# A change to a kernel

A Trainium2 kernel in raw Bass. Each change is traced through the code before it is run; then its result is given, and at the end why.

## The inputs

From the reference program:

~~~python
kernel_name = 'mk_vit_tower_d1_tok_img1024_r4_df9e49'
~~~

The reference program's inputs, by name, type and shape:

~~~text
x: float32 [64, 3, 224, 224]
L0_tok_W: float32 [256, 768]
L0_tok_b: float32 [256]
L0_attn_log_A: float32 [256]
L0_attn_W_B: float32 [256, 256]
L0_attn_b_B: float32 [256]
L0_attn_W_C: float32 [256, 256]
L0_attn_b_C: float32 [256]
L0_attn_W_D: float32 [256, 256]
L0_attn_b_D: float32 [256]
L0_attn_log_dt: float32 [1]
L0_ffn_in_proj_w: float32 [768, 256]
L0_ffn_in_proj_b: float32 [768]
L0_ffn_out_proj_w: float32 [256, 256]
L0_ffn_out_proj_b: float32 [256]
L0_ffn_ln1_g: float32 [256]
L0_ffn_ln1_b: float32 [256]
L0_ffn_ln2_g: float32 [256]
L0_ffn_ln2_b: float32 [256]
L0_ffn_wg: float32 [256, 8]
L0_ffn_w1: float32 [8, 256, 1024]
L0_ffn_b1: float32 [8, 1024]
L0_ffn_w2: float32 [8, 1024, 256]
L0_ffn_b2: float32 [8, 256]
~~~

## The kernel

This version passes the check below. Parts that the changes do not touch are left out, as marked.

~~~python
import concourse.bass as bass
from concourse import mybir
from contextlib import ExitStack
F32 = mybir.dt.float32
F32R = mybir.dt.float32r
BF16 = mybir.dt.bfloat16
I32 = mybir.dt.int32
ALU = mybir.AluOpType
ACT = mybir.ActivationFunctionType
AX_X = mybir.AxisListType.X
P = 128
L, N = 64, 196
S = L * N
D = 256
FT = D // P
# ... lines 16 to 23 left out
G = 2 * P
NG = S // G
# ... lines 26 to 28 left out
FOLD = 6
# ... lines 30 to 33 left out
W_B = W_TOK + KT * D
W_C = W_B + FT * D
W_D = W_C + FT * D
W_QKV = W_D + FT * D
W_OUT = W_QKV + FT * 3 * D
WCOLS = W_OUT + FT * D
class At:
    def __init__(self, t, c, u=2):
        self.t, self.c, self.u = t, c, u
    def back(self, s):
        return At(self.t, self.c - s, self.u)
    def n(self):
        return self.c if isinstance(self.t, int) else self.t * self.u + self.c
    def slot(self, r):
        return self.c % r
    def turn(self, r):
        return self.c // r if isinstance(self.t, int) else self.t * (self.u // r) + self.c // r
    def valid(self, count):
        return not isinstance(self.t, int) or 0 <= self.c < count
def wait(eng, sem, value, most=None):
    if isinstance(value, int):
        if most is not None:
            value = min(value, most)
        if value <= 0:
            return
    eng.wait_ge(sem, value)
def apart(eng, passed):
    eng.sem_inc(passed, 1)
def run(eng, step, first, last, lo, hi, u=2):
    for c in range(first, lo):
        step(At(0, c, u))
    with eng.Fori(0, (hi - lo) // u) as t:
        for c in range(u):
            step(At(t, lo + c, u))
    for c in range(hi, last):
        step(At(0, c, u))
def build(nc, xt, w_tok, b_tok, log_a, w_b, b_b, w_c, b_c, w_d, b_d, log_dt, w_in, b_qk, b_v, w_o, b_o,
# ... lines 71 to 74 left out
    with ExitStack() as ctx:
        def sb(name, shape, dt=F32, c=ctx):
            return c.enter_context(nc.sbuf_tensor(name, shape, dt))
        def sem(name):
            return ctx.enter_context(nc.semaphore(name))
# ... lines 80 to 89 left out
        decay = sb("decay", [P, FT, G + N])
# ... lines 91 to 93 left out
        before = sb("before", [P, P], BF16)
# ... lines 95 to 109 left out
        xf = sb("xf", [P, 2, KT * G], F32, patches)
        x_loaded = [sem(f"x_loaded{i}") for i in range(2)]
        with ExitStack() as pre:
# ... lines 113 to 125 left out
            weights = ((W_TOK, w_tok), (W_B, w_b), (W_C, w_c), (W_D, w_d), (W_QKV, w_in), (W_OUT, w_o))
# ... lines 127 to 139 left out
            def _(act):
# ... lines 141 to 145 left out
                for i, (off, src) in enumerate(weights):
                    part = slice(off, off + src.shape[1])
                    act.wait_ge(w_loaded[i], 16)
                    nc.scalar.activation(wh[:, part], wf[:, part], ACT.Copy).then_inc(hi_done, 1)
# ... lines 150 to 170 left out
                    last = nc.tensor.matmul(ps_bo[:], bvb[:, t, :], wf[:, W_OUT + t * D:W_OUT + (t + 1) * D],
                                            start=(t == 0), stop=(t == FT - 1))
                last.then_inc(bo_done, 1)
            @blk.vector
            def _(dve):
                v = nc.vector
                count = [0]
                def link(ins):
                    count[0] += 1
                    ins.then_inc(own, 1)
                    dve.wait_ge(own, count[0])
                v.memset(mhalf[:], -0.5)
                v.memset(c_eps[:], EPS)
                v.memset(one_row[:], 1.0)
                v.memset(ones_b[:], 1.0)
                v.memset(oh_acc[:], 0.0)
                v.memset(fill[:, 0:OFF_S], 0.0)
                v.memset(fill[:, OFF_S:ROW], FAR)
                dve.wait_ge(pre_iota, 6)
                link(v.tensor_copy(colf[:], coli[:]))
                link(v.tensor_copy(lcolf[:], lcoli[:]))
                link(v.tensor_copy(partf[:, 0:1], parti[:, 0:1]))
                v.tensor_copy(rank8[:], tmp8[:])
                v.tensor_copy(ebase[:], tmpe[:])
                link(v.tensor_copy(s_tab[:], stabi[:]))
                link(v.tensor_scalar(partf[:, 1:2], partf[:, 0:1], float(L), None, ALU.is_ge))
                link(v.scalar_tensor_tensor(partf[:, 2:3], partf[:, 1:2], -float(L), partf[:, 0:1], ALU.mult, ALU.add))
                v.tensor_scalar(ident[:], colf[:], partf[:, 0:1], None, ALU.is_equal)
                v.tensor_scalar(before[:], colf[:], partf[:, 0:1], None, ALU.is_gt)
                v.tensor_scalar(later_l[:], lcolf[:], partf[:, 2:3], None, ALU.is_gt)
                link(v.tensor_scalar(same_l[:], lcolf[:], partf[:, 2:3], None, ALU.is_equal))
                link(v.tensor_scalar(partf[:, 3:4], partf[:, 1:2], 1.0 - float(L * N), None, ALU.mult))
                link(v.tensor_scalar(s_tab[:], s_tab[:], partf[:, 3:4], None, ALU.add))
                link(v.tensor_scalar(partf[:, 3:4], partf[:, 1:2], -1.0, 1.0, ALU.mult, ALU.add))
                link(v.tensor_scalar(colf[:], colf[:], float(L), None, ALU.is_ge))
                link(v.tensor_scalar(first_n[:], colf[:], partf[:, 3:4], None, ALU.mult))
                link(v.tensor_tensor(first_n[:], first_n[:], same_l[:], ALU.mult))
                for i, (off, src) in enumerate(weights):
                    part = slice(off, off + src.shape[1])
                    dve.wait_ge(hi_done, i + 1)
                    v.tensor_tensor(wl[:, part], wf[:, part], wh[:, part].bitcast(F32), ALU.subtract)
                dve.wait_ge(c_in_sem, 6 * 16)
                link(v.tensor_copy(bvb[:], c_bv.unsqueeze(2).to_broadcast([P, FT, P])))
                v.engine_nop().then_inc(bo_ready, 1)
                dve.wait_ge(dt_col, 2)
                v.tensor_scalar(c_bbdt, c_bb, c_dt, None, ALU.mult)
                v.tensor_scalar(c_a, c_a, c_dt, -1.0, ALU.mult, ALU.mult).then_inc(a_arg, 1)
                dve.wait_ge(act_own, 1)
                link(v.tensor_copy(decay[:], c_a.unsqueeze(2).to_broadcast([P, FT, G + N])))
                link(v.memset(decay[:, :, 0:G + N:N], 0.0))
                dve.wait_ge(rows_in_sem, 8 * 16)
                link(v.tensor_tensor(r_bcd, r_bcd, r_bd, ALU.add))
                dve.wait_ge(bo_done, 1)
                link(v.tensor_tensor(r_bo, r_bo, ps_bo[:], ALU.add))
        def product(out_ps, pairs):
            terms = [(a, b) for (ah, al), (bh, bl) in pairs for a, b in ((ah, bh), (ah, bl), (al, bh))]
            for i, (a, b) in enumerate(terms):
                last = nc.tensor.matmul(out_ps, a, b, start=(i == 0), stop=(i == len(terms) - 1))
            return last
        def both(a, b, *idx):
            return a[idx], b[idx]
        with ExitStack() as pa:
            def pb(name, shape):
                return pa.enter_context(nc.psum_tensor(name, shape, F32))
            xh, xl = sb("xh", [P, 2, KT * G], F32R, pa), sb("xl", [P, 2, KT * G], F32R, pa)
# ... lines 236 to 242 stand in the diff
            h1o = sb("h1o", [P, 2, 2, D], F32, pa)
            x2o = sb("x2o", [P, 2, 2, D], F32, pa)
            stats, st_x = sb("stats_a", [P, 2, 6], F32, pa), sb("stats_x", [P, 2, 6], F32, pa)
            mv, mv_x = sb("mv_a", [P, 2, 2], F32, pa), sb("mv_xa", [P, 2, 2], F32, pa)
            nrm, nrm_x = sb("nrm_a", [P, 3, 2], F32, pa), sb("nrm_x", [P, 3, 2], F32, pa)
            h1b = sb("h1b", [P, 2, 2, D], F32, pa)
            w1s = sb("w1s", [P, FK * D], F32, pa)
            w2s = sb("w2s", [P, FK * D + FK], F32, pa)
            ps_h = [pb(f"ps_h{i}", [P, D]) for i in range(2)]
            ps_t = pb("ps_t", [P, FT * G])
            ps_b = pb("ps_b", [P, FT * G])
            ps_y = [pb(f"ps_y{i}", [P, 2 * D]) for i in range(2)]
            ps_f = pb("ps_f", [P, FT * D])
            ps_fb = pb("ps_fb", [1, D])
            h1_stored = [sem(f"h1_stored{i}") for i in range(2)]
            x2_stored = [sem(f"x2_stored{i}") for i in range(2)]
            x_st, x_mv, x_sd, x_rs, x_nm, x2_done = (sem("a_x2" + s) for s in ("st", "mv", "sd", "rs", "nm", ""))
            sd_done, rs_done, nm_done = (sem("a_" + s) for s in ("sd_done", "rs_done", "nm_done"))
            (x_hi, x_lo, tok_done, h_done, st_done, mv_done, u_done, ut_done, u_hi, u_lo, bu_ps, bu_done,
             scan_done, s_hi, s_lo, y_done, hb_done, h1_done) = (sem("a_" + s) for s in (
                 "x_hi", "x_lo", "tok_done", "h_done", "stats_done", "meanvar_done", "u_done",
                 "uT_done", "u_hi", "u_lo", "bu_ps", "bu_done", "scan_done", "s_hi", "s_lo", "y_done", "hb_done",
                 "h1_done"))
            w1_loaded, w2_loaded, fold_ps, fold_out, fb_ps, fb_out, fb_in = (sem(s) for s in (
                "w1_loaded", "w2_loaded", "fold_ps", "fold_out", "fold_bias_ps", "fold_bias_out",
                "fold_bias_loaded"))
            h1b_done = sem("a_h1b_done")
            blk = pa.enter_context(nc.Block())
            h1_grp, x2_grp = (t.rearrange("(g s p) d -> g p s d", s=2, p=P) for t in (h1_dram, x2_dram))
            @blk.sync
            def _(sp):
                def load(m):
                    wait(sp, x_hi, m.n() - 1)
                    wait(sp, x_lo, m.n() - 1)
                    sp.dma_start(xf[:, m.slot(2), :], xt[m.n()]).then_inc(x_loaded[m.slot(2)], 16)
                def store(m):
                    wait(sp, h1b_done, m.n() + 1)
                    sp.dma_start(h1_grp[m.n()], h1b[:, m.slot(2)]).then_inc(h1_stored[m.slot(2)], 16)
                    wait(sp, x2_done, m.n() * 2 + 2)
                    sp.dma_start(x2_grp[m.n()], x2o[:, m.slot(2)]).then_inc(x2_stored[m.slot(2)], 16)
                sp.dma_start(b12[:], b2c).then_inc(fb_in, 16)
                sp.dma_start(w1s[:], w1t[0]).then_inc(w1_loaded, 16)
                sp.dma_start(w2s[:], w2[0]).then_inc(w2_loaded, 16)
                load(At(0, 2))
                def next_expert(k):
                    if k.slot(FOLD) == 4:
                        wait(sp, fold_ps, k.turn(FOLD) + 1)
                        sp.dma_start(w1s[:], w1t[k.turn(FOLD) + 1]).then_inc(w1_loaded, 16)
                    elif k.slot(FOLD) == 5:
                        wait(sp, fb_ps, k.turn(FOLD) + 1)
                        sp.dma_start(w2s[:], w2[k.turn(FOLD) + 1]).then_inc(w2_loaded, 16)
                def step(k):
                    if k.valid(FOLD * (NE - 1)):
                        next_expert(k)
                    if k.back(-3).valid(NG):
                        load(k.back(-3))
                    if k.back(4).valid(NG):
                        store(k.back(4))
                run(sp, step, 0, NG + 4, 6, 42, FOLD)
                for i in range(2):
                    sp.wait_ge(h1_stored[i], 16 * ((NG + 1 - i) // 2))
                    sp.wait_ge(x2_stored[i], 16 * ((NG + 1 - i) // 2))
            @blk.scalar
            def _(act):
                def split_x(m):
                    p = m.slot(2)
                    wait(act, x_loaded[p], (m.turn(2) + 1) * 16)
                    wait(act, tok_done, m.n() * 2 - 2)
# ... lines 311 to 318 stand in the diff
                    for t in range(FT):
                        nc.scalar.activation(bu[:, m.slot(2), t, :], ps_b[:, t * G:(t + 1) * G], ACT.Identity,
                                             bias=c_bbdt[:, t:t + 1], scale=c_dt).then_inc(bu_done, 1)
                def split_s(m):
                    wait(act, scan_done, m.n() * 2 + 2)
                    wait(act, y_done, m.n() - 1)
                    nc.scalar.activation(sh[:, m.slot(2), :], xs[:, m.slot(2)].rearrange("p t g -> p (t g)"),
                                         ACT.Copy).then_inc(s_hi, 1)
                def dev_h(m, s):
                    wait(act, mv_done, m.n() * 2 + s + 1)
                    nc.scalar.activation(nrm[:, 0, s:s + 1], mv[:, s, 1:2], ACT.Sqrt, bias=c_eps[:]).then_inc(sd_done, 1)
                def norm_u(m, s):
                    p = m.slot(2)
                    wait(act, nm_done, m.n() * 2 + s + 1)
                    wait(act, ut_done, m.n() - 1)
                    nc.scalar.activation(u[:, p, s, :], h[:, p, s, :], ACT.Identity, bias=nrm[:, 2, s:s + 1],
                                         scale=nrm[:, 1, s:s + 1]).then_inc(u_done, 1)
                def dev_x(m):
                    wait(act, x_mv, m.n() * 2 + 2)
                    nc.scalar.activation(nrm_x[:, 0, :], mv_x[:, :, 1], ACT.Sqrt, bias=c_eps[:]).then_inc(x_sd, 1)
                def norm_x(m):
                    p = m.slot(2)
                    wait(act, x_nm, m.n() + 1)
                    wait(act, x2_stored[p], m.turn(2) * 16)
                    for s in range(2):
                        nc.scalar.activation(x2o[:, p, s, :], h1o[:, p, s, :], ACT.Identity, bias=nrm_x[:, 2, s:s + 1],
                                             scale=nrm_x[:, 1, s:s + 1]).then_inc(x2_done, 1)
# ... lines 346 to 355 stand in the diff
                        e = k.turn(FOLD)
                        wait(act, fold_ps, e + 1)
                        nc.scalar.activation(w12[:, bass.ds(e, 1), :].rearrange("p a d -> p (a d)"), ps_f[:],
                                             ACT.Copy).then_inc(fold_out, 1)
                run(act, step, 0, NG + 4, 6, 42, FOLD)
            @blk.gpsimd
            def _(pool):
                def split_x(m):
                    p = m.slot(2)
                    wait(pool, x_hi, m.n() + 1)
                    wait(pool, tok_done, m.n() * 2 - 2)
                    if isinstance(m.t, int) and m.c == 2:
                        pool.wait_ge(x_lo, 2)
                    nc.gpsimd.tensor_tensor(xl[:, p, :], xf[:, p, :], xh[:, p, :].bitcast(F32),
                                            ALU.subtract).then_inc(x_lo, 1)
                def add_bias(m):
                    p = m.slot(2)
                    wait(pool, h_done, m.n() * 2 + 2)
                    wait(pool, h1_done, m.n() - 2)
                    nc.gpsimd.tensor_tensor(hb[:, m.slot(3)], h[:, p], r_bcd.unsqueeze(1).to_broadcast([P, 2, D]),
                                            ALU.add).then_inc(hb_done, 1)
                def add_out(m):
                    p = m.slot(2)
                    wait(pool, h1_done, m.n() + 1)
                    wait(pool, h1_stored[p], m.turn(2) * 16)
# ... lines 381 to 400 stand in the diff
                    wait(dve, bu_done, m.n() * 2 + 1 + t)
                    wait(dve, s_hi, m.n() - 1)
                    wait(dve, scan_done, m.n() * 2 - 1 + t)
                    first = isinstance(m.t, int) and m.c == 0
                    v.tensor_tensor_scan(xs[:, p, t, :], decay[:, t, bass.ds(m.n() * G % N, G)], bu[:, p, t, :],
                                         0.0 if first else xs[:, 1 - p, t, G - 1:G],
                                         ALU.mult, ALU.add).then_inc(scan_done, 1)
                def split_s(m):
                    p = m.slot(2)
                    wait(dve, s_hi, m.n() + 1)
                    wait(dve, y_done, m.n() - 1)
                    v.tensor_tensor(sl[:, p, :], xs[:, p].rearrange("p t g -> p (t g)"), sh[:, p, :].bitcast(F32),
                                    ALU.subtract).then_inc(s_lo, 1)
                def hidden(m, s):
                    p, n = m.slot(2), m.n() * 2 + s + 1
                    if s == 0:
                        wait(dve, hb_done, m.n() - 1)
                    wait(dve, u_done, m.n() * 2 - 2)
                    wait(dve, tok_done, n)
                    v.tensor_tensor(h[:, p, s, :], ps_h[s][:], r_btok, ALU.add).then_inc(h_done, 1)
                def stats_h(m, s):
                    wait(dve, h_done, m.n() * 2 + s + 1)
                    v.bn_stats(stats[:, s, :], h[:, m.slot(2), s, :]).then_inc(st_done, 1)
                def mean_h(m, s):
                    wait(dve, st_done, m.n() * 2 + s + 1)
                    wait(dve, u_done, m.n() * 2 - 2)
                    apart(dve, passed["dve"])
                    v.bn_aggr(mv[:, s, :], stats[:, s, :]).then_inc(mv_done, 1)
                def scale_h(m, s):
                    n = m.n() * 2 + s + 1
                    wait(dve, sd_done, n)
                    wait(dve, u_done, n - 2)
                    v.reciprocal(nrm[:, 1, s:s + 1], nrm[:, 0, s:s + 1]).then_inc(rs_done, 1)
                def shift_h(m, s):
                    wait(dve, rs_done, m.n() * 2 + s + 1)
                    v.scalar_tensor_tensor(nrm[:, 2, s:s + 1], mv[:, s, 0:1], -1.0, nrm[:, 1, s:s + 1], ALU.mult,
                                           ALU.mult).then_inc(nm_done, 1)
                def residual(m):
                    p = m.slot(2)
                    wait(dve, y_done, m.n() + 1)
                    wait(dve, hb_done, m.n() + 1)
                    wait(dve, h1b_done, m.n() - 1)
                    wait(dve, x2_done, m.n() * 2 - 2)
                    v.tensor_tensor(h1o[:, p], ps_y[p][:].rearrange("p (s d) -> p s d", s=2), hb[:, m.slot(3)],
                                    ALU.add).then_inc(h1_done, 1)
                def stats_x(m):
                    wait(dve, h1_done, m.n() + 1)
                    for s in range(2):
                        v.bn_stats(st_x[:, s, :], h1o[:, m.slot(2), s, :]).then_inc(x_st, 1)
                def mean_x(m):
                    wait(dve, x_st, m.n() * 2 + 2)
                    wait(dve, x2_done, m.n() * 2)
                    apart(dve, passed["dve"])
                    for s in range(2):
                        v.bn_aggr(mv_x[:, s, :], st_x[:, s, :]).then_inc(x_mv, 1)
                def scale_x(m):
                    wait(dve, x_sd, m.n() + 1)
                    v.reciprocal(nrm_x[:, 1, :], nrm_x[:, 0, :]).then_inc(x_rs, 1)
                def shift_x(m):
                    wait(dve, x_rs, m.n() + 1)
                    v.scalar_tensor_tensor(nrm_x[:, 2, :], mv_x[:, :, 0], -1.0, nrm_x[:, 1, :], ALU.mult,
                                           ALU.mult).then_inc(x_nm, 1)
                def fold_bias(k):
                    if k.slot(FOLD) == 5 and k.valid(FOLD * NE):
                        e = k.turn(FOLD)
                        wait(dve, fb_ps, e + 1)
                        if isinstance(k.t, int):
                            dve.wait_ge(fb_in, 16)
                        row = b12[0:1, bass.ds(e, 1), :].rearrange("p a d -> p (a d)")
                        v.tensor_tensor(row, ps_fb[:], row, ALU.add).then_inc(fb_out, 1)
                for m in range(2):
                    dve.wait_ge(x_hi, m + 1)
                    v.tensor_tensor(xl[:, m, :], xf[:, m, :], xh[:, m, :].bitcast(F32), ALU.subtract).then_inc(x_lo, 1)
# ... lines 474 to 486 stand in the diff
            @blk.tensor
            def _(pe):
                def tokens(m, s):
                    p = m.slot(2)
                    if s == 0:
                        wait(pe, x_lo, m.n() + 1)
                    wait(pe, h_done, m.n() * 2 + s - 1)
                    last = product(ps_h[s][:],
                                   [(both(xh, xl, slice(None), p, slice(t * G + s * P, t * G + (s + 1) * P)),
                                     both(wh, wl, slice(None), slice(W_TOK + t * D, W_TOK + (t + 1) * D)))
                                    for t in range(KT)])
                    last.then_inc(tok_done, 1)
                def turn_u(m):
                    p = m.slot(2)
                    wait(pe, u_done, m.n() * 2 + 2)
                    wait(pe, u_lo, m.n())
                    for s in range(2):
                        for t in range(FT):
                            last = nc.tensor.transpose(ps_t[:, t * G + s * P:t * G + (s + 1) * P],
# ... lines 506 to 512 stand in the diff
                        last = product(ps_b[:, o * G:(o + 1) * G],
                                       [(both(wh, wl, slice(None), slice(W_B + t * D + o * P, W_B + t * D + (o + 1) * P)),
                                         both(uh, ul, slice(None), p, slice(t * G, (t + 1) * G))) for t in range(FT)])
                    last.then_inc(bu_ps, 1)
                def outputs(m):
                    p = m.slot(2)
                    wait(pe, s_lo, m.n() + 1)
# ... lines 520 to 528 stand in the diff
                    if k.slot(FOLD) == 0:
                        wait(pe, w1_loaded, (e + 1) * 16)
                        wait(pe, w2_loaded, (e + 1) * 16)
                        wait(pe, fold_out, e)
                    if k.slot(FOLD) == 4:
                        wait(pe, fb_out, e)
                        if isinstance(k.t, int):
                            pe.wait_ge(fb_in, 16)
                    if k.slot(FOLD) in (0, 2):
                        for f in range(FK):
                            last = nc.tensor.matmul(ps_f[:, c * D:(c + 1) * D], w1s[:, f * D + c * P:f * D + (c + 1) * P],
                                                    w2s[:, f * D:(f + 1) * D], start=(f == 0), stop=(f == FK - 1))
                        if c == 1:
                            last.then_inc(fold_ps, 1)
                    if k.slot(FOLD) == 4:
                        for f in range(FK):
                            last = nc.tensor.matmul(ps_fb[:], w2s[:, FK * D + f:FK * D + f + 1], w2s[:, f * D:(f + 1) * D],
                                                    start=(f == 0), stop=(f == FK - 1))
                        last.then_inc(fb_ps, 1)
                def step(k):
                    if k.valid(NG):
                        tokens(k, 0)
# ... lines 551 to 562 stand in the diff
            def pb(name, shape):
                return pb_.enter_context(nc.psum_tensor(name, shape, F32))
            x2 = sb("x2", [P, 2, 2, D], F32, pb_)
            x2b = sb("x2b", [P, 2, 2, D], F32, pb_)
            xh, xl = sb("x2h", [P, FT * G], F32R, pb_), sb("x2l", [P, FT * G], F32R, pb_)
            q, kk = sb("q", [P, FT * G], F32, pb_), sb("k", [P, FT * G], F32, pb_)
            va = sb("va", [P, 2, 2, H, HS], F32, pb_)
            ss = sb("ss", [P, 2 * H, L], F32, pb_)
            eb = sb("eb", [P, H * P], F32, pb_)
            et = sb("et", [P, H * P], F32, pb_)
            o = sb("o", [P, 2, H, HD], F32, pb_)
            oh_, ol_ = sb("oTh", [P, FT * G], F32R, pb_), sb("oTl", [P, FT * G], F32R, pb_)
            z = sb("z", [P, 2, D], F32, pb_)
            zg = sb("zg", [P, 2, D], F32, pb_)
            y1t = sb("y1t", [P, FT * G], F32, pb_)
            rows = sb("rows", [P, 2, 2, ROW], F32, pb_)
            mx = sb("mx", [P, 2 * H], F32, pb_)
            rinv = sb("rinv", [P, 2, H], F32, pb_)
            small = sb("small", [P, 16], F32, pb_)
            lmax, esum, cmax, slot_f = (small[:, i:i + 2] for i in (0, 2, 4, 6))
            slot_i = sb("slot_i", [P, 2, 2], I32, pb_)
            dl, el, cand, pos = (sb(s, [P, 2, NE], F32, pb_) for s in ("dl", "el", "cand", "pos"))
            oh = sb("oh", [P, 2, NE], BF16, pb_)
            zn = sb("zn", [P, 2, D], F32, pb_)
            st_z, mv_z = sb("st_z", [P, 2, 6], F32, pb_), sb("mv_z", [P, 2, 2], F32, pb_)
            ve_z, rs_z, nm_z = (sb(s, [P, 2], F32, pb_) for s in ("ve_z", "rs_z", "nm_z"))
            b_0, b_1, b_3, b_4 = (pb(f"b_{i}", [P, 512]) for i in (0, 1, 3, 4))
            ps_s = pb("ps_s", [P, 512])
            ps_o = pb("ps_o", [P, 2, 512])
            b_2 = ps_o[:, 1, :]
            ps_r = pb("ps_r", [P, 512])
            logit = ps_r[:, 0:2 * NE].rearrange("p (s e) -> p s e", s=2)
            order = ps_r[:, 256:256 + 2 * NE].rearrange("p (s e) -> p s e", s=2)
            x_loaded = [sem(f"b_x_loaded{i}") for i in range(2)]
            r_loaded = [sem(f"b_row_loaded{i}") for i in range(2)]
            scattered = [sem(f"b_scattered{i}") for i in range(2)]
            names = ("x2b x2T x2hi x2lo v_ps v_out q_ps q_out k_ps k_out s_ps max sub exp et_ps "
                     "et_out av_ps rinv o oT o_hi o_lo out_ps z zst zmv zve zrs znm zn zg y1 y1T_ps y1T logit_ps lmax "
                     "dlog elog esum gate cand cmax onehot acc order_ps pos posm slot slot_i ohcopy scopy ones").split()
            Q = {s: sem("b_" + s) for s in names}
            row_ranks = sem("b_row_ranks")
            h1_tok, x2_tok = (a.rearrange("(l j s t) d -> t j l s d", l=L, j=NG, s=2, t=2) for a in (h1_dram, x2_dram))
            blk = pb_.enter_context(nc.Block())
            @blk.sync
            def _(sp):
                def load(m):
                    p = m.slot(2)
                    wait(sp, Q["x2T"], m.n() - 1)
                    wait(sp, Q["x2b"], m.n() - 1)
                    for t in range(2):
                        sp.dma_start(x2[t * L:(t + 1) * L, p], x2_tok[t, m.n()]).then_inc(x_loaded[p], 16)
                def load_row(m):
                    p = m.slot(2)
                    wait(sp, scattered[p], m.turn(2) * 32)
                    for t in range(2):
                        sp.dma_start(rows[t * L:(t + 1) * L, p, :, D:2 * D], h1_tok[t, m.n()]).then_inc(r_loaded[p], 16)
                load(At(0, 0))
                load(At(0, 1))
                def step(k):
                    if k.back(-2).valid(NG):
                        load(k.back(-2))
                    if k.back(2).valid(NG):
                        load_row(k.back(2))
                run(sp, step, 0, NG + 2, 6, 46)
            @blk.scalar
            def _(act):
                A = nc.scalar.activation
                def o_hi(m):
                    wait(act, Q["oT"], m.n() + 1)
                    wait(act, Q["out_ps"], m.n())
                    A(oh_[:], b_2, ACT.Copy).then_inc(Q["o_hi"], 1)
# ... lines 634 to 637 left out
                def v_out(m):
# ... lines 639 to 642 left out
                    A(va[:, m.slot(2), :, :, 0:HD], b_3[:].rearrange("p (s h d) -> p s h d", s=2, h=H),
                      ACT.Copy).then_inc(Q["v_out"], 1)
                def qk_out(m, ps, dst, at, done):
# ... lines 646 to 648 left out
                    for t in range(FT):
                        A(dst[:, t * G:(t + 1) * G], src[:, t * G:(t + 1) * G], ACT.Identity,
# ... lines 651 to 654 left out
                def et_out(m):
                    wait(act, Q["et_ps"], m.n() + 1)
                    wait(act, Q["av_ps"], m.n())
                    A(et[:], b_1[:], ACT.Copy).then_inc(Q["et_out"], 1)
# ... lines 659 to 664 left out
                def x_hi(m):
                    wait(act, Q["x2T"], m.n() + 1)
                    A(xh[:], b_2, ACT.Copy).then_inc(Q["x2hi"], 1)
                def y1t_out(m):
                    wait(act, Q["y1T_ps"], m.n() + 1)
                    wait(act, Q["logit_ps"], m.n())
                    A(y1t[:], b_0[:], ACT.Copy).then_inc(Q["y1T"], 1)
                def step(k):
                    for m, stage in ((k.back(3), z_norm), (k.back(2), o_hi), (k.back(1), exps), (k, v_out),
# ... lines 674 to 676 left out
                        if m.valid(NG):
                            stage(m)
                run(act, step, -1, NG + 4, 6, 48)
            @blk.gpsimd
            def _(pool):
# ... lines 682 to 690 left out
                def add_bias(m):
                    p = m.slot(2)
                    wait(pool, x_loaded[p], (m.turn(2) + 1) * 32)
                    wait(pool, Q["z"], m.n() - 1)
                    g.tensor_tensor(x2b[:, p], x2[:, p], r_bo.unsqueeze(1).to_broadcast([P, 2, D]),
                                    ALU.add).then_inc(Q["x2b"], 1)
# ... lines 697 to 717 left out
                def step(k):
                    for m, stage in ((k.back(4), count), (k.back(4), send), (k, add_bias), (k.back(2), rstd)):
                        if m.valid(NG):
                            stage(m)
                run(pool, step, 0, NG + 4, 6, 48)
# ... lines 723 to 725 left out
            def _(dve):
# ... lines 727 to 750 left out
                def residual(m):
# ... lines 752 to 807 left out
                    v.tensor_reduce(slot_f, pos[:], AX_X, ALU.add).then_inc(Q["slot"], 1)
                def step(k):
                    for m, stage in ((k.back(2), o_norm), (k.back(3), shift), (k.back(1), softmax), (k.back(3), y1),
                                     (k.back(2), o_lo), (k.back(4), place), (k.back(-1), x_lo),
                                     (k.back(3), top_logit), (k.back(3), expert), (k.back(2), residual),
                                     (k.back(3), gates), (k.back(2), mean)):
                        if m.valid(NG):
                            stage(m)
                run(dve, step, -1, NG + 4, 6, 48)
# ... lines 817 to 827 left out
            def _(pe):
                mm = nc.tensor.matmul
                def turn(dst, src, at):
                    for s in range(2):
                        for t in range(FT):
                            last = nc.tensor.transpose(dst[:, t * G + s * P:t * G + (s + 1) * P], src(s, t), ident[:])
                    return last
                def values(m):
                    wait(pe, Q["x2lo"], m.n() + 1)
                    wait(pe, Q["v_out"], m.n())
                    for s in range(2):
                        last = product(b_3[:, s * D:(s + 1) * D],
                                       [(both(xh, xl, slice(None), slice(t * G + s * P, t * G + (s + 1) * P)),
                                         both(wh, wl, slice(None), slice(W_QKV + t * 3 * D + 2 * D, W_QKV + (t + 1) * 3 * D)))
                                        for t in range(FT)])
                    last.then_inc(Q["v_ps"], 1)
                def heads(m, dst, at, done):
                    for c in range(FT):
                        last = product(dst[:, c * G:(c + 1) * G],
                                       [(both(wh, wl, slice(None), slice(W_QKV + t * 3 * D + at + c * P,
                                                                         W_QKV + t * 3 * D + at + (c + 1) * P)),
                                         both(xh, xl, slice(None), slice(t * G, (t + 1) * G))) for t in range(FT)])
# ... lines 850 to 856 left out
                def gate(m):
                    wait(pe, Q["y1T"], m.n() + 1)
                    wait(pe, Q["pos"], m.n())
                    for s in range(2):
                        for t in range(FT):
                            last = mm(logit[:, s, :], y1t[:, t * G + s * P:t * G + (s + 1) * P], wg_sb[:, t, :],
                                      start=(t == 0), stop=(t == FT - 1))
                    last.then_inc(Q["logit_ps"], 1)
                def project(m):
# ... lines 866 to 868 left out
                    for s in range(2):
                        last = product(b_0[:, s * D:(s + 1) * D],
                                       [(both(oh_, ol_, slice(None), slice(t * G + s * P, t * G + (s + 1) * P)),
                                         both(wh, wl, slice(None), slice(W_OUT + t * D, W_OUT + (t + 1) * D)))
# ... lines 873 to 885 left out
                def scores(m):
# ... lines 887 to 890 left out
                    for s in range(2):
                        for t in range(2):
                            for hh in range(H):
                                b, a = hh // 2, hh % 2
                                r, c = slice(a * HD, (a + 1) * HD), slice(b * G + s * P + t * L, b * G + s * P + (t + 1) * L)
# ... lines 896 to 907 left out
                def attend(m):
# ... lines 909 to 914 left out
                    for s in range(2):
                        for t in range(2):
                            for hh in range(H):
                                r, c = slice(t * L, (t + 1) * L), (s * 2 + hh // 2) * P + (hh % 2) * L
# ... lines 919 to 926 left out
                def turn_o(m):
                    wait(pe, Q["o"], m.n() + 1)
                    of = o[:].rearrange("p s h d -> p s (h d)")
                    turn(b_2, lambda s, t: of[:, s, t * P:(t + 1) * P], 0).then_inc(Q["oT"], 1)
                def step(k):
                    for m, stage in ((k, values), (k.back(2), turn_o), (k, queries), (k, keys), (k.back(3), turn_y),
                                     (k.back(-1), turn_x), (k.back(1), turn_e), (k.back(3), gate),
                                     (k.back(2), project), (k, scores), (k.back(1), attend), (k.back(3), rank)):
                        if m.valid(NG):
                            stage(m)
                run(pe, step, -1, NG + 4, 6, 48)
        with ExitStack() as pc:
            def pb(name, shape):
                return pc.enter_context(nc.psum_tensor(name, shape, F32))
# ... lines 941 to 966 left out
            ps_t = [pb(f"c_ps_t{i}", [P, FT * P]) for i in range(2)]
# ... lines 968 to 978 left out
            def _(sp):
# ... lines 980 to 991 left out
                run(sp, load, 0, TILES, 12, TILES - 6, 6)
            @blk.scalar
            def _(act):
                def y_out(k):
                    wait(act, yt_ps, k.n() + 1)
                    wait(act, mm_ps, k.n() - 1)
                    nc.scalar.activation(yt[:, k.slot(2), :], ps_t[k.slot(2)][:], ACT.Copy).then_inc(yt_out, 1)
# ... lines 999 to 1003 left out
                def step(k):
                    for m, stage in ((k, y_out), (k.back(1), dev)):
                        if m.valid(TILES):
                            stage(m)
# ... lines 1008 to 1011 left out
                run(act, step, 0, TILES + 1, 12, TILES - 6, 6)
            @blk.gpsimd
            def _(pool):
# ... lines 1015 to 1029 left out
                run(pool, send, 0, TILES, 12, TILES - 6, 6)
# ... lines 1031 to 1033 left out
            def _(dve):
# ... lines 1035 to 1081 left out
                def residual(k):
# ... lines 1083 to 1113 left out
                def step(k):
                    for m, stage in ((k, keep), (k.back(1), centre), (k, residual), (k.back(1), scale), (k, stats),
                                     (k.back(1), finish), (k, mean)):
                        if m.valid(TILES):
                            stage(m)
                run(dve, step, 0, TILES + 1, 12, TILES - 6, 6)
            @blk.tensor
            def _(pe):
                mm = nc.tensor.matmul
                mm(ps_c[:], ones_b[:], oh_acc[:], start=True, stop=True).then_inc(cnt_ps, 1)
                for i in range(2):
                    half = slice(4 * i, 4 * i + 4)
# ... lines 1126 to 1130 left out
                def turn_y(k):
# ... lines 1132 to 1134 left out
                    for t in range(FT):
                        last = nc.tensor.transpose(ps_t[k.slot(2)][:, t * P:(t + 1) * P], row[:, b, t * P:(t + 1) * P],
# ... lines 1137 to 1149 left out
                def step(k):
                    for m, stage in ((k, turn_y), (k.back(1), expert)):
                        if m.valid(TILES):
                            stage(m)
                run(pe, step, 0, TILES + 1, 12, TILES - 6, 6)
def kernel(**inputs):
# ... lines 1156 to 1158 left out
    a = {k: np.asarray(v) for k, v in inputs.items()}
# ... lines 1160 to 1164 left out
    x = a["x"].reshape(L, 3, 14, 16, 14, 16).transpose(0, 1, 2, 4, 3, 5).reshape(NG, G, KT, P)
    arrays = {
        "xt": np.ascontiguousarray(x.transpose(0, 3, 2, 1).reshape(NG, P, KT * G)),
# ... lines 1168 to 1191 left out
~~~

## The check

Each version is built for the chip and then run in the instruction-level simulator with its race detector on. The run must end, and the outputs must be finite and agree with the reference within bounds. A version can fail by a data race, a semaphore race, a deadlock, NaN or inf, wrong values, a read of memory that it has not written, or a refusal by the build. The simulator fills memory that was never written with NaN and refuses most reads of bytes that still belong to an earlier tile.

## Change 1, to the kernel above

~~~diff
--- before.py
+++ after.py
@@ -236,7 +236,7 @@
             h = sb("h", [P, 2, 2, D], F32, pa)
             hb = sb("hb", [P, 3, 2, D], F32, pa)
             u = sb("u", [P, 2, 2, D], F32, pa)
-            uh, ul = sb("uh", [P, 2, FT * G], F32R, pa), sb("ul", [P, 2, FT * G], F32R, pa)
+            uh, ul = sb("uh", [P, 3, FT * G], F32R, pa), sb("ul", [P, 3, FT * G], F32R, pa)
             bu = sb("bu", [P, 2, FT, G], F32, pa)
             xs = sb("xs", [P, 2, FT, G], F32, pa)
             sh, sl = sb("sh", [P, 2, FT * G], F32R, pa), sb("sl", [P, 2, FT * G], F32R, pa)
@@ -311,8 +311,8 @@
                     nc.scalar.activation(xh[:, p, :], xf[:, p, :], ACT.Copy).then_inc(x_hi, 1)
                 def split_u(m):
                     wait(act, ut_done, m.n() + 1)
-                    wait(act, y_done, m.n() - 1)
-                    nc.scalar.activation(uh[:, m.slot(2), :], ps_t[:], ACT.Copy).then_inc(u_hi, 1)
+                    wait(act, y_done, m.n() - 2)
+                    nc.scalar.activation(uh[:, m.slot(3), :], ps_t[:], ACT.Copy).then_inc(u_hi, 1)
                 def inputs(m):
                     wait(act, bu_ps, m.n() + 1)
                     wait(act, scan_done, m.n() * 2 - 2)
@@ -346,10 +346,10 @@
                 split_x(At(0, 0))
                 split_x(At(0, 1))
                 def step(k):
-                    for m, stage in ((k.back(3), inputs), (k.back(4), dev_x), (k.back(3), split_s),
+                    for m, stage in ((k.back(3), inputs), (k.back(3), split_s), (k.back(4), dev_x),
                                      (k.back(4), norm_x), (k, lambda m: dev_h(m, 0)), (k, lambda m: norm_u(m, 0)),
-                                     (k, lambda m: dev_h(m, 1)), (k.back(-2), split_x),
-                                     (k, lambda m: norm_u(m, 1)), (k.back(1), split_u)):
+                                     (k.back(1), split_u), (k, lambda m: dev_h(m, 1)), (k.back(-2), split_x),
+                                     (k, lambda m: norm_u(m, 1))):
                         if m.valid(NG):
                             stage(m)
                     if k.slot(FOLD) == 3 and k.valid(FOLD * NE):
@@ -381,20 +381,20 @@
                     nc.gpsimd.tensor_tensor(h1b[:, p], h1o[:, p], r_be2.unsqueeze(1).to_broadcast([P, 2, D]),
                                             ALU.add).then_inc(h1b_done, 1)
                 def step(k):
-                    if k.valid(NG):
-                        add_bias(k)
                     if k.back(-2).valid(NG):
                         split_x(k.back(-2))
-                    if k.back(3).valid(NG):
-                        add_out(k.back(3))
-                run(pool, step, 0, NG + 3, 6, 42, FOLD)
+                    if k.back(1).valid(NG):
+                        add_bias(k.back(1))
+                    if k.back(4).valid(NG):
+                        add_out(k.back(4))
+                run(pool, step, 0, NG + 4, 6, 42, FOLD)
             @blk.vector
             def _(dve):
                 v = nc.vector
                 def split_u(m):
-                    p = m.slot(2)
+                    p = m.slot(3)
                     wait(dve, u_hi, m.n() + 1)
-                    wait(dve, y_done, m.n() - 1)
+                    wait(dve, y_done, m.n() - 2)
                     v.tensor_tensor(ul[:, p, :], ps_t[:], uh[:, p, :].bitcast(F32), ALU.subtract).then_inc(u_lo, 1)
                 def scan(m, t):
                     p = m.slot(2)
@@ -474,13 +474,13 @@
                 def of(stage, i):
                     return lambda m: stage(m, i)
                 def step(k):
-                    for m, stage in ((k.back(3), of(scan, 0)), (k.back(3), of(scan, 1)), (k.back(4), scale_x),
-                                     (k, of(hidden, 0)), (k.back(4), shift_x), (k, of(stats_h, 0)),
-                                     (k.back(3), split_s), (k, of(mean_h, 0)), (k, of(hidden, 1)),
+                    for m, stage in ((k.back(3), of(scan, 0)), (k.back(3), of(scan, 1)), (k.back(4), residual),
+                                     (k.back(3), split_s), (k.back(4), stats_x), (k.back(4), mean_x),
+                                     (k, of(hidden, 0)), (k.back(4), scale_x), (k, of(stats_h, 0)),
+                                     (k.back(4), shift_x), (k, of(mean_h, 0)), (k, of(hidden, 1)),
                                      (k, of(scale_h, 0)), (k, of(stats_h, 1)), (k, of(shift_h, 0)),
-                                     (k, of(mean_h, 1)), (k, of(scale_h, 1)), (k, of(shift_h, 1)),
-                                     (k, fold_bias), (k.back(3), residual), (k.back(1), split_u),
-                                     (k.back(3), stats_x), (k.back(3), mean_x)):
+                                     (k, of(mean_h, 1)), (k.back(1), split_u), (k, of(scale_h, 1)),
+                                     (k, of(shift_h, 1)), (k, fold_bias)):
                         if m.valid(NG):
                             stage(m)
                 run(dve, step, 0, NG + 4, 6, 42, FOLD)
@@ -506,7 +506,7 @@
                                                        u[:, p, s, t * P:(t + 1) * P], ident[:])
                     last.then_inc(ut_done, 1)
                 def inputs(m):
-                    p = m.slot(2)
+                    p = m.slot(3)
                     wait(pe, u_lo, m.n() + 1)
                     wait(pe, bu_done, m.n() * 2)
                     for o in range(FT):
@@ -520,9 +520,10 @@
                     wait(pe, h1_done, m.n() - 1)
                     for s in range(2):
                         last = product(ps_y[p][:, s * D:(s + 1) * D],
-                                       [(both(a, b, slice(None), p, slice(t * G + s * P, t * G + (s + 1) * P)),
+                                       [(both(a, b, slice(None), i, slice(t * G + s * P, t * G + (s + 1) * P)),
                                          both(wh, wl, slice(None), slice(w + t * D, w + (t + 1) * D)))
-                                        for a, b, w in ((uh, ul, W_D), (sh, sl, W_C)) for t in range(FT)])
+                                        for a, b, w, i in ((uh, ul, W_D, m.slot(3)), (sh, sl, W_C, p))
+                                        for t in range(FT)])
                     last.then_inc(y_done, 1)
                 def fold(k):
                     e, c = k.turn(FOLD), k.slot(FOLD) // 2
@@ -551,12 +552,12 @@
                         tokens(k, 1)
                     if k.back(1).valid(NG):
                         turn_u(k.back(1))
-                    if k.back(3).valid(NG):
-                        outputs(k.back(3))
                     if k.valid(FOLD * NE):
                         fold(k)
                     if k.back(2).valid(NG):
                         inputs(k.back(2))
+                    if k.back(3).valid(NG):
+                        outputs(k.back(3))
                 run(pe, step, 0, NG + 3, 6, 48, FOLD)
         patches.close()
         with ExitStack() as pb_:
~~~

### Trace

**Step 1. The diff, hunk by hunk.**
- `uh`, `ul`: two slots become three, +2048 B per partition each.
- ACT `split_u`: slot(3), `y_done` threshold m-1 becomes m-2.
- ACT order: `split_s` goes before `dev_x`; `split_u(k-1)` moves between `norm_u(k,0)` and `dev_h(k,1)`.
- Pool: `split_x` first, `add_bias` on k-1, `add_out` on k-4, range to NG+4.
- DVE `split_u`: slot(3), `y_done` m-2.
- DVE order: `residual`, `stats_x`, `mean_x` run on k-4 near the top; `split_u(k-1)` follows `mean_h(k,1)`.
- PE `inputs` reads slot(3); PE `outputs` reads `uh/ul` by slot(3) and `sh/sl` by p.
- PE order: `fold`, `inputs(k-2)`, `outputs(k-3)`.

**Step 2. Slot arithmetic.** NG = 12544/256 = 49. `run` uses lo 6, u 6. In the loop n = 6t + c, and slot(3) = c % 3. Since 6 is a multiple of 3, c = 5 (k=6, back 1) gives slot 2 at n = 5, 11, 17. Writer and readers agree. In the PE loop, `outputs` at t=0, k=6 has m=3, slot 0, matching `split_u(3)`.

**Step 3. Can `split_u` overwrite a slot still in use?** `split_u(m)` reuses the slot of m-3. `wait(act, y_done, m.n() - 2)` means outputs 0..m-3 are complete. For m=3, `y_done`>=1 is outputs(0). inputs(0) sits earlier on PE, and the Trainium skill's TensorE page says matmuls complete in program order. DVE's old read of `uh` ended before `u_lo`, which inputs(0) awaited. The DVE write of `ul` carries the same threshold. outputs(m) needs `u_lo`>=m+1, already met by its own inputs(m) one PE step before.

**Step 4. ps_t.** It is 512 fp32, one bank. PE turn_u(m) waits `u_lo`>=m, so DVE `split_u(m-1)` is finished, and that one waited `u_hi`>=m. ACT reads after `ut_done`, DVE after `u_hi`. No two engines are in that bank together. Moving the calls did not move these waits.

**Step 5. Does the new ACT/DVE interleave deadlock?** Step k in the middle:
- ACT inputs(k-3) needs `bu_ps`>=k-2, from PE step k-1. DVE scans then run, and ACT `split_s(k-3)` needs `scan_done`>=2k-4, given by those scans.
- DVE residual(k-4) needs `y_done`>=k-3, which is outputs(k-4) in PE step k-1. That needs `s_lo`>=k-3, from DVE step k-1.
- DVE `split_s` needs `s_hi`>=k-2; ACT gives it without needing DVE past the scans.
- ACT dev_x(k-4) needs mean_x(k-4), which precedes hidden(k,0). mean_x needs `x2_done`>=2k-8, norm_x(k-5), ACT step k-1.
- ACT norm_x(k-4) needs shift_x(k-4); DVE reaches it after hidden(k,0), which needs tokens(k,0), and after scale_x, which needs dev_x already issued.
- ACT norm_u(k,0) needs shift_h(k,0), before DVE `split_u`. ACT split_u(k-1) needs turn_u(k-1): `u_done`>=2k from ACT step k-1, `u_lo`>=k-1 from DVE step k-1, and tokens(k,1) ahead of it needs `h_done`>=2k, from DVE step k-1.
- DVE split_u(k-1) needs that ACT call. DVE scale_h(k,1) needs dev_h(k,1), which needs mean_h(k,1), before DVE `split_u`.

Every edge points to an earlier place, so no cycle appears.

**Step 6. Pool.** add_bias(k-1) waits `h_done`>=2k and `h1_done`>=k-3, i.e. residual(k-4), at the top of DVE step k. residual(k-4) needs `hb_done`>=k-3, pool step k-3. hidden(k,0) needs `hb_done`>=k-1, add_bias(k-2) in pool step k-1; ahead of it split_x(k+1) needs `x_hi`>=k+2 from ACT step k-1 and `tok_done`>=2k from PE step k-1. At start, hidden(2,0) needs add_bias(0) in pool step 1, behind split_x(3), whose ACT half runs in ACT step 1. Pool split_x(2) now comes first, and still has `pool.wait_ge(x_lo, 2)` after the two DVE increments.

**Step 7. Does the later add_bias leave h or hb unprotected?** hidden(m) rewrites h of m-2 after `hb_done`>=m-1, so add_bias(m-2) is done, and `u_done`>=2m-2 covers norm_u(m-2). hb[m%3] is rewritten after `h1_done`>=m-2, so residual(m-3) is done. Both are exact counts.

**Step 8. h1o, h1b, ps_y and the x statistics.** residual(m) waits `h1b_done`>=m-1 (add_out(m-2)) and `x2_done`>=2m-2 (norm_x(m-2)). outputs(m) waits `h1_done`>=m-1, so ps_y[p] has been read. h1b is guarded by `h1_stored[p]`>=16*turn. stats_x(m) rewrites `st_x` after scale_x(m-1), whose `x_sd` came from dev_x, which waited `x_mv`. scale_x(m) rewrites `nrm_x` after mean_x(m) saw norm_x(m-1) finish. dev_x(m) rewrites row 0 after norm_x(m-1) saw `x_nm`.

**Step 9. xs, with DVE `split_s` after `residual`.** scan(m) overwrites xs of m-2. ACT's read is covered by `s_hi`>=m-1. DVE's own split_s(m-2) is covered by residual(m-2) in step m+2: its `y_done`>=m-1 implies `s_lo`>=m-1. scan(m) is in step m+3. The carry read has `scan_done`>=2m-1+t.

**Step 10. mv and nrm.** mean_h(k+1,0) overwrites what shift_h(k,0) read. scale_h(k,1) waited `sd_done`>=2k+2, and dev_h(k,1) still follows norm_u(k,0), which waited `nm_done`>=2k+1. Inserting `split_u` leaves this chain whole. RAW links keep `st_done`, `rs_done` and `mv_done`.

**Step 11. Fold and SP.** fold at k=6e needs `fold_out`>=e (ACT step 6e-3) and loads from SP steps 6e-2 and 6e-1. fb_out>=e is from DVE step 6e-1. SP store(k-4) needs add_out(k-4) in pool step k and norm_x(k-4) in ACT step k. load(k+3) needs `x_hi`>=k+2, from the step before. Nothing at step k waits on this load.

**Step 12. Last trips.** add_bias(48) is at k=49, add_out(48) and residual(48) at k=52, inside NG+4=53. outputs(48) is at k=51, inside NG+3=52. PE loop ends at k=47, ACT/DVE/Pool at 41, and no loop index passes NG.

**Step 13. Operands and space.** DVE `split_u` still has one PSUM input; Pool touches only SBUF. The growth is 4096 B per partition. Some allocations are left out, so the total cannot be formed; the printed buffers suggest room below about 208 KiB.

**Step 14. Weighing.** No fault was found. The riskiest access is the write to `uh[:, m.slot(3), :]` under a looser threshold, closed by `wait(act, y_done, m.n() - 2)` with three slots. The remaining doubt is unseen space and a missed same-engine ordering. The forecast is a pass.

Verdict before the run: it passes the check (chance of passing: 88 in 100).

### Result

The version passed the check. It also gave the right result on a Trainium2 chip.

## Why change 1 passed

A near version deadlocked:

~~~text
DeadlockException: Deadlock detected!
simulate(): machine quiescent with 9 timeline(s) still parked — deadlock:
  Core 0: DVE waits for ACT, ACT waits for DVE.
  The program has branches, so an instruction said to be still to come may never run.
  Core 0: DVE is stuck at I-1448 (TensorTensor, kernel.py:398): a_u_hi (Sem142) is 0 and must be >= 1. ACT I-485 (Activation, kernel.py:315) would add 1, but comes 1 instruction after I-483, where ACT is stuck; 18 more instructions would add to it.
[cut]
~~~

From that version to this one (the hunks that bear on the fault; 3 others are left out):

~~~diff
--- before.py
+++ after.py
@@ -312,6 +312,6 @@
                 def split_u(m):
                     wait(act, ut_done, m.n() + 1)
-                    wait(act, y_done, m.n() - 1)
-                    nc.scalar.activation(uh[:, m.slot(2), :], ps_t[:], ACT.Copy).then_inc(u_hi, 1)
+                    wait(act, y_done, m.n() - 2)
+                    nc.scalar.activation(uh[:, m.slot(3), :], ps_t[:], ACT.Copy).then_inc(u_hi, 1)
                 def inputs(m):
                     wait(act, bu_ps, m.n() + 1)
@@ -347,8 +347,8 @@
                 split_x(At(0, 1))
                 def step(k):
-                    for m, stage in ((k.back(3), inputs), (k.back(4), dev_x), (k.back(3), split_s),
+                    for m, stage in ((k.back(3), inputs), (k.back(3), split_s), (k.back(4), dev_x),
                                      (k.back(4), norm_x), (k, lambda m: dev_h(m, 0)), (k, lambda m: norm_u(m, 0)),
-                                     (k, lambda m: dev_h(m, 1)), (k.back(-2), split_x),
-                                     (k, lambda m: norm_u(m, 1)), (k.back(1), split_u)):
+                                     (k.back(1), split_u), (k, lambda m: dev_h(m, 1)), (k.back(-2), split_x),
+                                     (k, lambda m: norm_u(m, 1))):
                         if m.valid(NG):
                             stage(m)
@@ -393,7 +393,7 @@
                 v = nc.vector
                 def split_u(m):
-                    p = m.slot(2)
+                    p = m.slot(3)
                     wait(dve, u_hi, m.n() + 1)
-                    wait(dve, y_done, m.n() - 1)
+                    wait(dve, y_done, m.n() - 2)
                     v.tensor_tensor(ul[:, p, :], ps_t[:], uh[:, p, :].bitcast(F32), ALU.subtract).then_inc(u_lo, 1)
                 def scan(m, t):
~~~

The easiest break is the early `(k.back(1), split_u)` on DVE. It waits for `u_hi`, and `scale_h(k,1)` and `shift_h(k,1)` come after it.

In the near version ACT issued `split_u` last, behind `norm_u(k,1)`. That call waits `nm_done` >= 2k+2, which only DVE's `shift_h(k,1)` gives. At k=1, DVE therefore parks on `a_u_hi` 0, needing 1. ACT is parked at `norm_u(1,1)`, just ahead of `split_u(0)`, because `nm_done` cannot reach 4 while DVE is parked. This fits the message: the `u_hi` increment comes one instruction after I-483.

The passing version puts `(k.back(1), split_u)` between `norm_u(k,0)` and `dev_h(k,1)`. The latest work of DVE that ACT then needs before its `split_u` is `shift_h(k,0)`, which precedes DVE's `split_u`.

The same hunk closes a second cycle that the run never reached. `dev_x(k-4)` stood before ACT's `split_s(k-3)`, while DVE now runs `mean_x(k-4)` after its own `split_s(k-3)`. From k=4 each side would wait for the other. Placing `split_s` before `dev_x` removes this.

The third slot is safe. `wait(act, y_done, m.n() - 2)` and its DVE twin prove that outputs(m-3), the last reader of that slot, has finished.

The deciding rule comes from the code: on in-order queues, a wait must not precede the work that its producer's queue still needs ahead of the awaited increment.

The trace in hindsight. Step 5 decided it. It notes that `norm_u(k,0)`, the call now just ahead of ACT's `split_u(k-1)`, needs a `shift_h(k,0)` that stands before DVE's `split_u`, and that ACT's `split_s` needs nothing from DVE past the scans. Those are the two edges the near version broke. Step 3 closes slot reuse with the right count, outputs(m-3).

Step 13 rested on left-out allocations and guessed at room. The passing build settles that the extra 4096 B per partition fit. The doubt in step 14 about a missed same-engine ordering was not borne out by the race detector or by the right result on the chip.

To carry over. When a stage that waits on another in-order engine is moved earlier, list what that engine still has queued ahead of the awaited increment, and check that none of it needs work now placed after the moved wait. When a ring gains a slot, recount the reuse threshold against the last reader.
